# A change to a kernel

A Trainium2 kernel in raw Bass. Each change is traced through the code before it is run; then its result is given, and at the end why.

## The inputs

From the reference program:

~~~python
kernel_name = 'mk_adaln_d1_jaxref_r8_8c77eb'
~~~

The reference program's inputs, by name, type and shape:

~~~text
L0_attn_x: float32 [4, 512, 128]
L0_attn_Wd_q_w: float32 [128, 64]
L0_attn_Wd_q_b: float32 [64]
L0_attn_Wu_q_w: float32 [64, 128]
L0_attn_Wu_q_b: float32 [128]
L0_attn_Wq_r_w: float32 [64, 128]
L0_attn_Wq_r_b: float32 [128]
L0_attn_Wk_r_w: float32 [128, 128]
L0_attn_Wk_r_b: float32 [128]
L0_attn_Wd_kv_w: float32 [128, 64]
L0_attn_Wd_kv_b: float32 [64]
L0_attn_Wu_k_w: float32 [64, 128]
L0_attn_Wu_k_b: float32 [128]
L0_attn_Wu_v_w: float32 [64, 128]
L0_attn_Wu_v_b: float32 [128]
L0_attn_Wo_w: float32 [128, 128]
L0_attn_Wo_b: float32 [128]
L0_ffn_Wqkv: float32 [6, 128, 3072]
L0_ffn_q_scale: float32 [6, 64]
L0_ffn_k_scale: float32 [6, 64]
L0_ffn_Wo: float32 [6, 1024, 128]
L0_ffn_ln_g: float32 [6, 128]
L0_ffn_ln_b: float32 [6, 128]
L0_ffn_W1: float32 [6, 128, 682]
L0_ffn_b1: float32 [6, 682]
L0_ffn_W2: float32 [6, 341, 128]
L0_ffn_b2: float32 [6, 128]
L0_c: float32 [4, 128]
L0_wmod: float32 [128, 768]
~~~

## The kernel

This version passes the check below. Parts that the changes do not touch are left out, as marked.

~~~python
import itertools
from contextlib import ExitStack
import numpy as np
import concourse.bass as bass
from concourse import mybir
F32 = mybir.dt.float32
F32R = mybir.dt.float32r
BF16 = mybir.dt.bfloat16
# ... lines 9 to 14 stand in the diff
AH, AD = 16, 8
AQ = 64
AG = 4
NG = AH // AG
DEPTH, H, DH, WIN = 6, 16, 64, 32
INNER = H * DH
HP = H // 2
NWIN = T // WIN
DI = int(D * 4 * 2 / 3)
DI_CHUNKS = [(c, min(P, DI - c)) for c in range(0, DI, P)]
NC = len(DI_CHUNKS)
EPS = 1e-5
# ... lines 27 to 33 stand in the diff
LT = 2 * B * UT
LB = 2 * B * TT
NT = DEPTH * LT
NB = DEPTH * LB
LAG = GT + 4
# ... lines 39 to 51 left out
        self.engine, self.passed = engine, {}
    def wait_ge(self, sem, value):
        if value > self.passed.get(sem.name, 0):
            self.passed[sem.name] = value
            self.engine.wait_ge(sem, value)
class Ring:
# ... lines 58 to 60 left out
    def take(self, by, *step):
        self.turn[step] = len(self.order)
        self.order.append(step)
        self.counts[by] = self.nth[step] = self.counts.get(by, 0) + 1
        self.by[step] = by
    def bank(self, *step):
        return self.banks[self.turn[step] % len(self.banks)]
    def fills(self, *step):
        return self.filled
    def empties(self, *step):
        return self.emptied[self.by[step]]
    def full(self, *step):
        return self.filled, self.turn[step] + 1
    def empty(self, *step):
        return self.empties(*step), self.nth[step]
    def free(self, *step):
        k = self.turn[step] - len(self.banks)
        return self.empty(*self.order[k]) if k >= 0 else (self.filled, 0)
def order_a():
    steps = [("mod",)]
    def prepare(b):
        for step in (("xT", b), ("norm", b), ("hT", b), ("ct", b, 0), ("ct", b, 1)):
# ... lines 83 to 101 left out
        for step in (("oT", b), ("proj", b), ("norm2", b)):
# ... lines 103 to 105 left out
    for _ in prepare(0):
        pass
    for _ in maxima(0, 0):
# ... lines 109 to 143 left out
        for _ in later:
            pass
        finishing = finish(b)
    for _ in finishing:
        pass
    return steps
def tile(n):
    i, n = divmod(n, LT)
    k, j = divmod(n, UT)
    return i, k // 2, k % 2, j // MU, (k % 2) * MU + j % MU
# ... lines 154 to 159 left out
def order_b():
    steps = [("split", *FIRST[0]), ("load", *FIRST[2]), ("split", *FIRST[1]), ("load", *FIRST[3])]
    steps += [("load_wo", 0, 0), ("load_wo", 0, 1), ("load_w2", 0), ("shift_parts", 0)]
    side = {}
    def at(n, *step):
        side.setdefault(n, []).append(step)
    for i in range(DEPTH):
        for b in range(B):
            n, f = i * LB + (b + 1) * BATCH, i * B + b
# ... lines 169 to 179 stand in the diff
        for half in range(2):
            m = n - 2 - (1 - half) * (TT - 1)
            at(m, "load", i + 1, "v", half)
            at(m + 1, "split", i + 1, "v", half)
            at(n + 1 - (1 - half) * TT, "load_wo", i + 1, half)
            for which in range(2):
                m = n - UT - (1 - half) * UT // 2 + which
                at(m, "load", i + 1, which, half)
                at(m + 1, "split", i + 1, which, half)
            m = n + 1 + 3 + NC + half
            at(m, "load", i + 1, "w1", half)
            at(m + 1, "split", i + 1, "w1", half)
# ... lines 192 to 197 stand in the diff
                steps.append(("norm_parts", n // GT - 1))
            if (n + 1) % (2 * UT) == 0 and n + 1 < NT:
# ... lines 200 to 207 stand in the diff
            if n % 2 == 1 and n < NT:
                steps.append(("swap", n - 1))
            if n % GT == 1 and GT < n <= NT + 1:
                steps.append(("norms", n // GT - 1))
            if n % GT == 3 and GT < n <= NT + 3:
                steps.append(("norm_rows", n // GT - 1))
            yield
    def aside(n):
        steps.extend(side.pop(n, []))
# ... lines 217 to 243 stand in the diff
            steps.append(("split", *FIRST[k]))
            if k + 2 < len(FIRST):
                steps.append(("load", *FIRST[k + 2]))
    for _ in attention():
# ... lines 248 to 251 left out
def build(nc, a, out):
    ctx = ExitStack()
    sem = lambda name: ctx.enter_context(nc.semaphore(name))
    def sb(scope, name, shape, dt=F32):
        return scope.enter_context(nc.sbuf_tensor(name, shape, dt))
    psum = ctx.enter_context(nc.psum_tensor("psum", [P, 8, 512], F32))
    bank = lambda i: psum[:, i, :]
# ... lines 259 to 261 left out
    ident = sb(ctx, "ident", [P, P])
    vecs = sb(ctx, "vecs", [P, NVEC])
    xT = sb(ctx, "xT", [P, B, T])
    rT = sb(ctx, "rT", [P, B, T])
    mod = sb(ctx, "mod", [P, 6, B])
    stats = sb(ctx, "stats", [P, TT, 6])
# ... lines 268 to 273 stand in the diff
    sa = ExitStack()
    x0 = sb(sa, "x0", [P, B * TT, P])
    cT = sb(sa, "cT", [P, B])
    sig = sb(sa, "sig", [P, B])
# ... lines 278 to 310 left out
    sa.close()
# ... lines 312 to 318 stand in the diff
    wv_hi = sb(ctx, "wv_hi", [P, 2, WCH], F32R)
    wv_lo = sb(ctx, "wv_lo", [P, 2, WCH], F32R)
    wo = sb(ctx, "wo", [P, HP, D])
# ... lines 322 to 355 stand in the diff
               0: lambda h: (wqk_hi[:, 0, h, :], wqk_lo[:, 0, h, :]),
# ... lines 357 to 360 left out
    for step in plan_a:
        nth_a[step] = sum(s[0] == step[0] for s in nth_a) + 1
        if step[0] in ("xT", "hT", "ct", "spread", "oT", "rT"):
            bank_a.take("act", *step)
        if step[0] in ("mod", "rope", "v", "pack", "maxima", "pack_m", "divide", "proj", "norm2"):
# ... lines 366 to 372 left out
    s_stats, s_mv, s_std, s_rstd, s_xn = (sem(f"s_{n}") for n in ("stats", "mv", "std", "rstd", "xn"))
# ... lines 374 to 391 left out
    bank_b = ring("b", (5, 6, 7))
# ... lines 393 to 404 stand in the diff
            bank_n.take("dve", *step)
# ... lines 406 to 409 left out
    s_cb = sem("s_constants_b_loaded")
# ... lines 411 to 413 left out
    s_fill_p, s_fill_d = sem("s_fills_pool"), sem("s_fills_dve")
    s_split_d, s_split_p = sem("s_split_dve"), sem("s_split_pool")
    s_xhi, s_xlo = sem("s_xs_hi"), sem("s_xs_lo")
# ... lines 417 to 432 stand in the diff
    def split_done(i, kind, half):
# ... lines 434 to 449 left out
    def tensor(engine):
        pe = Once(engine)
        def transpose_tiles(into, src):
            for t in range(TT):
                m = engine.transpose(into[:, t * P:(t + 1) * P], src(t), ident[:, :])
            return m
# ... lines 456 to 460 left out
        for step in plan_a:
            kind, *k = step
            if bank_a.turn.get(step) is not None:
                bk, fills = bank_a.bank(*step), bank_a.fills(*step)
# ... lines 465 to 565 left out
        for step in plan_b:
            kind, *k = step
            if step in bank_b.turn:
                bk, fills = bank_b.bank(*step), bank_b.fills(*step)
            if kind == "heads":
                n, = k
                i, b, half, which, m_ = tile(n)
# ... lines 573 to 596 stand in the diff
                pe.wait_ge(s_parts, g + 1)
                pe.wait_ge(*bank_n.free(*step))
                for t in range(TT):
                    m = engine.transpose(into[0:4 * GT, t * P:(t + 1) * P], rn2[:, t, :], ident[:, :])
                m.then_inc(bank_n.fills(*step), 1)
# ... lines 602 to 608 left out
            elif kind == "scores":
                n, = k
                _, _, half, t = where(n)
# ... lines 612 to 616 left out
                    pe.wait_ge(*bank_n.empty("scale", scaled_tile(n, j)))
# ... lines 618 to 626 left out
            elif kind == "values":
                n, = k
                i, b, half, t = where(n)
                pe.wait_ge(*split_done(i, "v", half))
# ... lines 631 to 665 stand in the diff
                    m = engine.matmul(bk[:, 0:P], wo[:, half * MU + j, :], onT[:, j, :], start=j == 0, stop=j == MU - 1)
                m.then_inc(fills, 1)
            elif kind == "token_major":
                f, = k
                pe.wait_ge(s_xs, 2 * (f + 1))
                pe.wait_ge(*bank_b.free(*step))
# ... lines 672 to 678 stand in the diff
                f, c = k
                c0, n = DI_CHUNKS[c]
                c0 += DI if kind == "gate" else 0
                pe.wait_ge(s_hlo, f + 1)
                pe.wait_ge(*split_done(f // B, "w1", 0))
# ... lines 684 to 702 left out
    def last_norm(step):
        norms = [s for s in plan_a[:plan_a.index(step)] if s[0] in ("norm", "norm2")]
# ... lines 705 to 709 left out
    def vector(engine):
# ... lines 711 to 729 left out
        for step in plan_a:
# ... lines 731 to 820 left out
            elif kind == "proj":
# ... lines 822 to 828 left out
                engine.tensor_tensor(xT[:, b, :], xT[:, b, :], yT[:, :], ALU.add).then_inc(s_x1, 1)
            elif kind == "norm2":
                dve.wait_ge(*bank_a.full(*step))
# ... lines 832 to 838 stand in the diff
                bk, empties = bank_b.bank(*step), bank_b.empties(*step)
            if kind == "split":
                if splits.index(step[1:]) < NFIRST:
                    hi_, lo_ = w_parts[k[1]](k[2])
                    w_ = w_raw[:, loads.index(step[1:]) % 2, 0:hi_.shape[1]]
# ... lines 844 to 847 left out
            elif kind == "shift_parts":
                f, = k
                for j, (rows, late) in enumerate(halves):
                    hi_, lo_ = (w_[rows, f % 2, WIN + late:] for w_ in (xs_hi, xs_lo))
                    dve.wait_ge(s_xhi, 2 * f + j + 1)
# ... lines 853 to 880 stand in the diff
                slot, nb, r_ = n % (2 * GT), bank_n.bank(*step), n // (2 * UT)
                dve.wait_ge(s_fill_d, 1)
                dve.wait_ge(s_rot, n + 1)
                dve.wait_ge(s_scb, (r_ - 1) * BATCH + half * TT + TT)
                dve.wait_ge(*bank_n.full(*step))
                if which == 0:
                    for hp in range(2):
                        s_ = slice(64 * hp, 64 * hp + 64)
# ... lines 889 to 891 left out
                else:
                    engine.tensor_tensor(kT[:, m_, WIN:], u[:, slot, :], nb, ALU.mult).then_inc(bank_n.empties(*step), 1)
            elif kind == "scores":
                n, = k
                sv = bank(4).rearrange("p (k j) -> p k j", j=2 * WIN)
                mb = smax[:, :].rearrange("p (k o) -> p k o", o=1).broadcast_to([P, HU, 2 * WIN])
# ... lines 898 to 928 stand in the diff
                r_ = rT[:, b, t * P:(t + 1) * P].rearrange("p (w s q) -> p w s q", w=2, s=2)
                if half:
                    dve.wait_ge(*bank_b.empty("product", n - TT))
                dve.wait_ge(*bank_b.full(*step))
                engine.tensor_tensor(r_, bk[:, 0:P].rearrange("p (s w q) -> p w s q", w=2, s=2), r_,
# ... lines 934 to 952 stand in the diff
                engine.tensor_tensor(hn_lo[:, :], hn, hn_hi[:, :].bitcast(F32), ALU.subtract).then_inc(s_hlo, 1)
            elif kind == "up":
                f, c = k
                n = DI_CHUNKS[c][1]
                dve.wait_ge(s_hlo, f + 1)
                if f:
                    dve.wait_ge(*bank_b.full("down", f - 1))
# ... lines 960 to 966 stand in the diff
                engine.scalar_tensor_tensor(out=rT[:, f % B, :], in0=bk, scalar=vec(("b2", f // B)), in1=rT[:, f % B, :],
                                            op0=ALU.add, op1=ALU.add).then_inc(empties, 1)
            elif kind == "write_out":
                b, = k
                dve.wait_ge(*bank_b.empty("down", (DEPTH - 1) * B + b))
                engine.scalar_tensor_tensor(out=xT[:, b, :], in0=rT[:, b, :], scalar=mod[:, 5, b:b + 1], in1=xT[:, b, :],
                                            op0=ALU.mult, op1=ALU.add).then_inc(s_y, 1)
    def scalar(engine):
        act = Once(engine)
        act.wait_ge(s_const, 32)
        for step in plan_a:
            kind, *k = step
            if bank_a.turn.get(step) is not None:
                bk, empties = bank_a.bank(*step), bank_a.empties(*step)
# ... lines 981 to 990 left out
            elif kind == "hT":
# ... lines 992 to 996 left out
                engine.activation(hT[:, :], bk, ACT.Identity, bias=mod[:, 0, b:b + 1],
                                  scale=mod[:, 1, b:b + 1]).then_inc(empties, 1)
            elif kind == "ct":
# ... lines 1000 to 1003 left out
                engine.activation((ctq, ctkv)[n][:, :], bk[0:AQ, :], ACT.Identity,
                                  bias=vec(("b_dq", "b_dkv")[n], AQ)).then_inc(empties, 1)
# ... lines 1006 to 1016 left out
            elif kind == "exps":
# ... lines 1018 to 1021 left out
                engine.activation(pT[:, half, hh, :, :], psum[:, 2 * (e % 2):2 * (e % 2) + 2, :], ACT.Exp,
                                  scale=1.0 / float(np.sqrt(np.float32(AH + AQ + AQ)))).then_inc(s_exp, 1)
# ... lines 1024 to 1032 left out
            elif kind == "rT":
# ... lines 1034 to 1036 left out
                engine.activation(rT[:, b, :], bk, ACT.Identity, bias=mod[:, 3, b:b + 1],
                                  scale=mod[:, 4, b:b + 1]).then_inc(empties, 1)
        act.wait_ge(*end_a)
        for step in plan_b:
            kind, *k = step
            if step in bank_b.turn:
                bk, empties = bank_b.bank(*step), bank_b.empties(*step)
            if kind == "shift_parts":
# ... lines 1045 to 1048 left out
                if f >= B:
                    act.wait_ge(*bank_b.empty("down", f - B))
                for rows, late in halves:
                    engine.copy(xs_hi[rows, f % 2, WIN + late:], rT[rows, f % B, 0:T - late]).then_inc(s_xhi, 1)
            elif kind == "heads":
                n, = k
# ... lines 1055 to 1072 stand in the diff
                    act.wait_ge(*bank_n.full("scale", (g - 2) * GT + GT - 1))
                act.wait_ge(*bank_n.full(*step))
# ... lines 1075 to 1107 stand in the diff
                act.wait_ge(*bank_b.full(*step))
                engine.copy(onT[:, :, :].rearrange("p k c -> p (k c)"), bk).then_inc(empties, 1)
            elif kind == "shifted":
# ... lines 1111 to 1118 stand in the diff
                f, = k
                if f:
                    act.wait_ge(*bank_b.full("feature_major", f - 1))
# ... lines 1122 to 1127 stand in the diff
                    act.wait_ge(*bank_b.full("down", f - 1))
                act.wait_ge(*bank_b.full(*step))
                engine.activation(hn, bk, ACT.Identity, bias=vec(("b", f // B)), scale=vec(("g", f // B))).then_inc(empties, 1)
                if f:
                    act.wait_ge(*bank_b.full("up", f - 1, NC - 1))
                act.wait_ge(*bank_b.empty(*step))
                engine.copy(hn_hi[:, :], hn).then_inc(s_hhi, 1)
# ... lines 1135 to 1144 stand in the diff
                act.wait_ge(*bank_b.full(*step))
                engine.copy(xn_all, bk).then_inc(empties, 1)
    def gpsimd(engine):
        pool = Once(engine)
        engine.memset(epsc[:, :], EPS).then_inc(s_fill, 1)
        engine.memset(vtok[:, :, :, :, :], 0.0).then_inc(s_fill, 1)
        engine.memset(mx[:, :, :], 0.0).then_inc(s_fill, 1)
# ... lines 1152 to 1158 stand in the diff
        pool.wait_ge(s_const, 32)
        pool.wait_ge(s_cb, 64)
        engine.tensor_copy(selr[:, :, :].rearrange("k g p -> k (g p)"), u[0:4 * GT, 0, :]).then_inc(s_fill_p, 1)
# ... lines 1162 to 1169 stand in the diff
                if splits.index(step[1:]) >= NFIRST:
                    i, w, half = k
                    hi_, lo_ = w_parts[w](half)
                    w_ = w_raw[:, loads.index(step[1:]) % 2, 0:hi_.shape[1]]
                    pool.wait_ge(*raw_loaded(*k))
                    if w == "v":
                        pool.wait_ge(*bank_b.full("values", last_unit(i - 1, half)))
                    elif w == "w1":
                        pool.wait_ge(*bank_b.full("up", i * B - 1, NC - 1))
                    else:
                        pool.wait_ge(s_heads, last_heads(i - 1, w, half) + 1)
# ... lines 1181 to 1186 stand in the diff
                pool.wait_ge(*swapped_in(n))
                engine.tensor_tensor(swapped[:, s_, :], swapped[:, s_, :], tabs[:, 2 * which + 1, :],
                                     ALU.mult).then_inc(s_sin, 1)
# ... lines 1190 to 1212 stand in the diff
            k_ = loads.index((i, w, half))
            src = a["w1"][i, :, half * DI:(half + 1) * DI] if w == "w1" else \
                a["wqkv"][i, :, (2 if w == "v" else w) * INNER + half * WCH:][:, 0:WCH]
            if k_ >= 2:
                sp.wait_ge(*split_done(*loads[k_ - 2]))
# ... lines 1218 to 1237 left out
        sp.wait_ge(*end_a)
        load(*FIRST[0])
# ... lines 1240 to 1246 stand in the diff
            if kind == "load":
                load(*k)
# ... lines 1249 to 1261 left out
            elif kind == "swap":
                n, = k
                r_, s_ = n % NRAW, n % NSWAP
                sp.wait_ge(s_raw, n + 2)
                sp.wait_ge(s_rot, n - 2)
                for hp in range(2):
                    for half in range(2):
# ... lines 1269 to 1279 stand in the diff
                sp.wait_ge(*bank_b.empty("values", n))
                engine.dma_start(v0[WIN:P, n % 2, :, :], now[0:P - WIN, :, :]).then_inc(s_v0[n % 2], 16)
            elif kind == "write_out":
# ... lines 1283 to 1293 left out
def constants():
# ... lines 1295 to 1324 left out
    sc = np.concatenate([sc, sc], -1)
    inv = (f(1.0) / sc).astype(f)
    s2 = np.where(np.arange(DH) < DH // 2, -1, 1).astype(f)
# ... lines 1328 to 1337 stand in the diff
        for hp in range(2):
            for part in range(2):
                selr[8 * part + 2 * k + hp, k, 64 * hp:64 * hp + 64] = 1
# ... lines 1341 to 1391 left out
~~~

## The check

Each version is built for the chip and then run in the instruction-level simulator with its race detector on. The run must end, and the outputs must be finite and agree with the reference within bounds. A version can fail by a data race, a semaphore race, a deadlock, NaN or inf, wrong values, a read of memory that it has not written, or a refusal by the build. The simulator fills memory that was never written with NaN and refuses most reads of bytes that still belong to an earlier tile. The race detector takes semaphore waits and drains, with what follows from them, as order. Queue order serves between TensorE's matmuls and transposes, except in the row-tile case below; on another engine it does not order a compute instruction's write after an earlier compute instruction's read, whatever the distance. It also counts as data races, when nothing orders them, two engines on one PSUM bank and 32-partition quadrant, reads included; two matmuls from different row tiles of one tiling mode into one bank and quadrant; and two Pool instructions in which different Q7 cores both read or both write the same 16 partitions, the cores being counted from each operand's start partition. A wait on an engine's compute instruction covers its earlier compute instructions. Most reads of SBUF or PSUM bytes last written under another tensor's name are refused, padding included.

## Change 1, to the kernel above

~~~diff
--- before.py
+++ after.py
@@ -9,6 +9,7 @@
 ALU = mybir.AluOpType
 ACT = mybir.ActivationFunctionType
 AX_X = mybir.AxisListType.X
+AX_XY = mybir.AxisListType.XY
 P = 128
 B, T, D = 4, 512, 128
 TT = T // P
@@ -27,7 +28,8 @@
 NEG = -1e30
 GT = 4
 WCH = INNER // 2
-NRAW, NSWAP = 4, 4
+NRAW, NSWAP, NSQ = 4, 4, 4
+SC = 32
 HU = H // 2
 MU = HU // 2
 UT = 2 * MU
@@ -169,11 +171,12 @@
             for k, name in ((0, "shifted"), (1, "token_major"), (2, "statistics"), (2.5, "scaled"), (3, "feature_major")):
                 at(n + k, name, f)
             for c in range(NC):
-                at(n + 4 + c, "gate", f, c)
-                at(n + 4 + c, "up", f, c)
-            at(n + 4 + NC, "down", f)
+                at(n + 4, "gate", f, c)
+            for c in range(NC):
+                at(n + 5 + c / 2, "up", f, c)
+            at(n + 3 + NC, "down", f)
             if i == DEPTH - 1:
-                at(n + 5 + NC, "write_out", b)
+                at(n + 4 + NC, "write_out", b)
         if i + 1 == DEPTH:
             break
         n = (i + 1) * LB
@@ -192,6 +195,8 @@
         at(n + 2 + 3 + NC, "load_w2", i + 1)
     def project():
         for n in range(NT + LAG):
+            if n % GT == 0 and 1 <= n <= NT:
+                steps.append(("square_sums", n // GT - 1))
             if n >= LAG:
                 steps.append(("scale", n - LAG))
             if n % GT == 3 and GT < n <= NT + 3:
@@ -200,8 +205,6 @@
                 steps.append(("shift_parts", (n + 1) // (2 * UT)))
             if n < NT:
                 steps.append(("heads", n))
-            if 1 <= n <= NT:
-                steps.append(("square_sums", n - 1))
             if n % 2 == 0 and 4 <= n < NT + 4:
                 steps.append(("rotate", n - 4))
                 steps.append(("rotate", n - 3))
@@ -217,27 +220,30 @@
     def attention():
         steps.append(("values", 0))
         steps.append(("scores", 0))
+        steps.append(("sums", 0))
+        steps.append(("blocks", 0))
+        steps.append(("move", 0))
+        steps.append(("scores", 1))
+        steps.append(("sums", 1))
         for n in range(NB):
-            steps.append(("transposes", n, 0))
-            steps.append(("transposes", n, 1))
-            if n:
-                steps.append(("output", n - 1))
             yield
             if n + 1 < NB:
-                steps.append(("scores", n + 1))
+                steps.append(("blocks", n + 1))
+            if n + 2 < NB:
+                steps.append(("scores", n + 2))
+            steps.append(("apply", n))
+            if n + 1 < NB:
+                steps.append(("move", n + 1))
             aside(n - 0.5)
-            steps.append(("apply", n, 0))
             yield
             if n + 1 < NB:
                 steps.append(("values", n + 1))
-            if n:
-                steps.append(("product", n - 1))
-            steps.append(("apply", n, 1))
+            if n + 2 < NB:
+                steps.append(("sums", n + 2))
+            steps.append(("product", n))
             aside(n)
-        steps.append(("output", NB - 1))
-        steps.append(("product", NB - 1))
     projecting = project()
-    for n in range(2 * UT + 1):
+    for n in range(2 * UT + 5):
         next(projecting)
         k = 2 + n // 2
         if n % 2 == 0 and k < len(FIRST):
@@ -268,6 +274,7 @@
     mv = sb(ctx, "mv", [P, TT, 2])
     rstd = sb(ctx, "rstd", [P, TT])
     epsc = sb(ctx, "epsc", [P, 1])
+    zeroc = sb(ctx, "zeroc", [P, 1])
     xn = sb(ctx, "xn", [P, TT, P])
     vec = lambda key, n=P: vecs[0:n, VEC[key]:VEC[key] + 1]
     xn_all = xn[:, :, :].rearrange("p t d -> p (t d)")
@@ -312,7 +319,7 @@
     identb = sb(ctx, "identb", [P, P], BF16)
     masks = sb(ctx, "masks", [P, 2, 512], BF16)
     tabs = sb(ctx, "tabs", [P, 4, T])
-    pairsel = sb(ctx, "pairsel", [P, GT, 2 * GT])
+    pairsel = sb(ctx, "pairsel", [P, SC])
     w_raw = sb(ctx, "w_raw", [P, 2, WCH])
     wqk_hi = sb(ctx, "wqk_hi", [P, 2, 2, WCH], F32R)
     wqk_lo = sb(ctx, "wqk_lo", [P, 2, 2, WCH], F32R)
@@ -322,34 +329,35 @@
     w1_hi = sb(ctx, "w1_hi", [P, 2 * DI], F32R)
     w1_lo = sb(ctx, "w1_lo", [P, 2 * DI], F32R)
     w2 = sb(ctx, "w2", [P, NC, D])
-    xs = sb(ctx, "xs", [P, T])
     xs_hi = sb(ctx, "xs_hi", [P, 2, WIN + T], F32R)
     xs_lo = sb(ctx, "xs_lo", [P, 2, WIN + T], F32R)
     raw = sb(ctx, "raw", [P, NRAW, T])
     swapped = sb(ctx, "swapped", [P, NSWAP, T])
-    sq = sb(ctx, "sq", [P, 2, T])
+    sq = sb(ctx, "sq", [P, NSQ, T])
     u = sb(ctx, "u", [P, 2 * GT, T])
-    nsq = sb(ctx, "nsq", [2 * GT, T])
-    rn = sb(ctx, "rn", [P, 2, TT, 2 * GT])
-    mhalf = sb(ctx, "mhalf", [P, TT * 2 * GT])
+    nsq = sb(ctx, "nsq", [P, T])
+    mhalf = sb(ctx, "mhalf", [P, TT])
+    rq = sb(ctx, "rq", [P, 3, TT * 2 * GT])
+    shiftn = sb(ctx, "shiftn", [P, TT])
     rn2 = sb(ctx, "rn2", [P, TT, 4 * GT])
+    rn_x, rn_y, rn_t = (rq[:, j, :] for j in range(3))
     rnT = sb(ctx, "rnT", [4 * GT, 2, T], F32R)
     selr = sb(ctx, "selr", [4 * GT, GT, P], F32R)
     qz = sb(ctx, "qz", [P, HP, NWIN, 2, WIN])
     kT = sb(ctx, "kT", [P, HP, WIN + T])
-    v1 = sb(ctx, "v1", [P, 2, HU, DH + 1])
-    v0 = sb(ctx, "v0", [P, 2, HU, DH + 1])
+    v1 = sb(ctx, "v1", [P, 2, HU, DH])
+    v0 = sb(ctx, "v0", [P, 2, HU, DH])
     smax = sb(ctx, "smax", [P, HU])
     sdiff = sb(ctx, "sdiff", [P, HU, 2 * WIN])
-    px = sb(ctx, "px", [P, HU, P])
-    pxT = sb(ctx, "pxT", [P, HU, P])
+    px = sb(ctx, "px", [P, 2, HU, WIN])
+    pt = sb(ctx, "pt", [P, 2, HU, WIN])
+    pxT = sb(ctx, "pxT", [P, 2, 2, HU, WIN])
     rd = sb(ctx, "rd", [P, HU])
-    on = sb(ctx, "on", [P, HU, DH])
     onT = sb(ctx, "onT", [P, MU, P])
     hn_hi = sb(ctx, "hn_hi", [P, T], F32R)
     hn_lo = sb(ctx, "hn_lo", [P, T], F32R)
-    gel = sb(ctx, "gel", [P, T])
     hid = sb(ctx, "hid", [P, NC, T])
+    xs = hid[:, 1, :]
     hn = hid[:, 0, :]
     w_parts = {"v": lambda h: (wv_hi[:, h, :], wv_lo[:, h, :]),
                "w1": lambda h: (w1_hi[:, h * DI:(h + 1) * DI], w1_lo[:, h * DI:(h + 1) * DI]),
@@ -393,12 +401,10 @@
     bank_n = ring("n", (3,))
     loads, splits = [FIRST[0], FIRST[1]], []
     for step in plan_b:
-        if step[0] in ("values", "output", "token_major", "feature_major", "gate", "write_out"):
+        if step[0] in ("values", "apply", "token_major", "feature_major", "gate", "write_out"):
             bank_b.take("act", *step)
-        if step[0] in ("apply", "product", "up", "down"):
+        if step[0] in ("product", "up", "down"):
             bank_b.take("dve", *step)
-        if step[0] == "transposes":
-            bank_b.take(("act", "dve")[step[2]], *step)
         if step[0] == "norm_rows":
             bank_n.take("act", *step)
         if step[0] in ("norms", "scale"):
@@ -417,16 +423,16 @@
     s_heads, s_raw, s_sq, s_cos = sem("s_heads"), sem("s_raw"), sem("s_sq"), sem("s_cos")
     s_swap = [sem(f"s_swap{k}") for k in range(NSWAP // 2)]
     s_sin, s_rot = sem("s_sin"), sem("s_rotated")
-    s_ssum, s_nsq, s_pow = sem("s_square_sums"), sem("s_nsq"), sem("s_rnorm")
-    s_rhi, s_parts = sem("s_rn_hi"), sem("s_rn_parts")
+    s_ssum, s_nsq, s_ln, s_y0 = sem("s_square_sums"), sem("s_nsq"), sem("s_ln"), sem("s_rnorm_guess")
+    s_newton, s_parts = sem("s_rnorm_op"), sem("s_rn_parts")
     s_scb, s_smax, s_sdiff, s_px = sem("s_scores"), sem("s_smax"), sem("s_sdiff"), sem("s_px")
+    s_sum, s_pn, s_pt, s_pxT = sem("s_prob_sums"), sem("s_pn"), sem("s_pt"), [sem("s_pxT_even"), sem("s_pxT_odd")]
     s_v0z = sem("s_v0_zeros")
     s_v0 = [sem("s_v0_even"), sem("s_v0_odd")]
     s_rd = sem("s_rd")
     s_xs = sem("s_xs")
-    s_statsb, s_mvb, s_var, s_rstdb, s_xnb = (sem(f"s_{n}_b") for n in ("stats", "mv", "var", "rstd", "xn"))
+    s_statsb, s_mvb, s_var, s_rstdb, s_nmr, s_xnb = (sem(f"s_{n}_b") for n in ("stats", "mv", "var", "rstd", "nmr", "xn"))
     s_hn, s_hhi, s_hlo = sem("s_hn"), sem("s_hn_hi"), sem("s_hn_lo")
-    s_gel = sem("s_gel")
     s_y = sem("s_y")
     s_out = sem("s_out")
     NFIRST = len(FIRST)
@@ -573,24 +579,24 @@
                 cols = slice((m_ % MU) * P, (m_ % MU + 1) * P)
                 pe.wait_ge(s_xlo, 2 * (i * B + b + 1))
                 pe.wait_ge(*split_done(i, which, half))
+                pe.wait_ge(s_cos, n - 1)
                 pe.wait_ge(s_sq, n - 1)
                 mm3(bank(n % 2), (wqk_hi[:, which, half, cols], wqk_lo[:, which, half, cols]),
                     (xs_hi[:, b % 2, WIN:], xs_lo[:, b % 2, WIN:])).then_inc(s_heads, 1)
             elif kind == "square_sums":
-                n, = k
-                pe.wait_ge(s_sq, n + 1)
-                pe.wait_ge(s_nsq, n // GT)
-                engine.matmul(bank(2)[0:2 * GT, :], pairsel[:, n % GT, :], sq[:, n % 2, :], start=n % GT == 0,
-                              stop=n % GT == GT - 1).then_inc(s_ssum, 1)
+                g, = k
+                pe.wait_ge(s_sq, GT * (g + 1))
+                pe.wait_ge(s_nsq, g)
+                for j in range(GT):
+                    m = engine.matmul(bank(2)[SC * j:SC * (j + 1), :], pairsel[:, :], sq[:, (GT * g + j) % NSQ, :],
+                                      start=True, stop=True)
+                m.then_inc(s_ssum, 1)
             elif kind == "norms":
                 g, = k
                 into = bank_n.bank(*step)
                 pe.wait_ge(s_nsq, g + 1)
                 pe.wait_ge(*bank_n.free(*step))
-                for t in range(TT):
-                    m = engine.transpose(into[:, t * 2 * GT:(t + 1) * 2 * GT], nsq[:, t * P:(t + 1) * P],
-                                         ident[0:2 * GT, 0:2 * GT])
-                m.then_inc(bank_n.fills(*step), 1)
+                transpose_tiles(into, lambda t: nsq[:, t * P:(t + 1) * P]).then_inc(bank_n.fills(*step), 1)
             elif kind == "norm_rows":
                 g, = k
                 into = bank_n.bank(*step)
@@ -631,35 +637,24 @@
                 pe.wait_ge(*bank_b.free(*step))
                 mm3(bk, [p_[:, b % 2, WIN + t * P:WIN + (t + 1) * P] for p_ in (xs_hi, xs_lo)],
                     [w_[:, half, :] for w_ in (wv_hi, wv_lo)]).then_inc(fills, 1)
-            elif kind == "transposes":
-                n, q = k
-                pe.wait_ge(s_px, 2 * n + 2)
-                pe.wait_ge(*bank_b.free(*step))
-                transpose_tiles(bk, lambda t: px[:, 4 * q + t, :]).then_inc(fills, 1)
             elif kind == "apply":
-                n, g = k
-                pe.wait_ge(*bank_b.empty("transposes", n, g))
-                pe.wait_ge(*bank_b.empty("values", n))
+                n, = k
+                pe.wait_ge(s_pxT[n % 2], 128 * (n // 2 + 1))
                 pe.wait_ge(s_v0z, n // TT + 1)
                 pe.wait_ge(*v0_loaded(n))
+                pe.wait_ge(*bank_b.empty("values", n))
                 pe.wait_ge(*bank_b.free(*step))
-                for h in range(4):
-                    j, hp = divmod(4 * g + h, 2)
+                for j in range(MU):
                     for s_ in range(2):
-                        m = engine.matmul(bk[64 * s_:64 * s_ + 64, h * (DH + 1):(h + 1) * (DH + 1)],
-                                          pxT[:, 2 * j + s_, hp * 64:hp * 64 + 64],
-                                          (v1 if s_ else v0)[:, n % 2, 4 * g + h, :], start=True, stop=True)
+                        for hp in range(2):
+                            m = engine.matmul(bk[64 * hp:64 * hp + 64, (2 * j + s_) * 64:(2 * j + s_) * 64 + 64],
+                                              (v1 if s_ else v0)[:, n % 2, 2 * j + hp, :], pxT[:, hp, :, 2 * j + s_, :],
+                                              start=True, stop=True)
                 m.then_inc(fills, 1)
-            elif kind == "output":
-                n, = k
-                pe.wait_ge(*bank_b.empty("apply", n, 0))
-                pe.wait_ge(*bank_b.empty("apply", n, 1))
-                pe.wait_ge(*bank_b.free(*step))
-                transpose_tiles(bk, lambda t: on[:, 2 * t:2 * t + 2, :].rearrange("p h d -> p (h d)")).then_inc(fills, 1)
             elif kind == "product":
                 n, = k
                 i, b, half, t = where(n)
-                pe.wait_ge(*bank_b.empty("output", n))
+                pe.wait_ge(*bank_b.empty("apply", n))
                 pe.wait_ge(s_wo[half], 16 * (i + 1))
                 pe.wait_ge(*bank_b.free(*step))
                 for j in range(MU):
@@ -672,7 +667,7 @@
                 transpose_tiles(bk, lambda t: xs[:, t * P:(t + 1) * P]).then_inc(fills, 1)
             elif kind == "feature_major":
                 f, = k
-                pe.wait_ge(s_xnb, TT * (f + 1))
+                pe.wait_ge(s_xnb, f + 1)
                 pe.wait_ge(*bank_b.free(*step))
                 transpose_tiles(bk, lambda t: xn[:, t, :]).then_inc(fills, 1)
             elif kind in ("gate", "up"):
@@ -832,7 +827,7 @@
                 normalise(step, lambda t: bk[:, t * P:(t + 1) * P]).then_inc(empties, 1)
         dve.wait_ge(*end_a)
         engine.memset(qz[:, :, :, :, :], 0.0).then_inc(s_fill_d, 1)
-        engine.memset(px[:, :, :], 0.0).then_inc(s_fill_d, 1)
+        engine.memset(pxT[:, :, :, :, :], 0.0).then_inc(s_fill_d, 1)
         for step in plan_b:
             kind, *k = step
             if step in bank_b.turn:
@@ -853,28 +848,22 @@
                     engine.tensor_tensor(lo_, rT[rows, f % B, 0:T - late], hi_.bitcast(F32), ALU.subtract).then_inc(s_xlo, 1)
             elif kind == "heads":
                 n, = k
-                which, slot = tile(n)[3], n % (2 * GT)
+                i, _, _, which, _ = tile(n)
+                slot = n % (2 * GT)
                 dve.wait_ge(s_cb, 64)
                 dve.wait_ge(s_fill_p, 6)
                 if n >= 2 * GT:
                     dve.wait_ge(*bank_n.empty("scale", n - 2 * GT))
-                dve.wait_ge(s_raw, n + 1)
-                engine.tensor_tensor(u[:, slot, :], raw[:, n % NRAW, :], tabs[:, 2 * which, :], ALU.mult).then_inc(s_cos, 1)
+                dve.wait_ge(s_heads, n + 1)
+                engine.scalar_tensor_tensor(out=u[:, slot, :], in0=bank(n % 2), scalar=vec(("ks" if which else "qs", i)),
+                                            in1=tabs[:, 2 * which, :], op0=ALU.mult, op1=ALU.mult).then_inc(s_cos, 1)
             elif kind == "norms":
                 g, = k
-                dve.wait_ge(s_parts, g - 1)
+                x_ = bank_n.bank(*step).rearrange("p (t k r) -> p t k r", t=TT, r=SC)[:, :, :, 0:2]
+                dve.wait_ge(s_parts, g)
                 dve.wait_ge(*bank_n.full(*step))
-                engine.tensor_scalar(rn[:, g % 2, :, :].rearrange("p t h -> p (t h)"), bank_n.bank(*step)[:, 0:TT * 2 * GT],
-                                     1e-24, None, ALU.max).then_inc(bank_n.empties(*step), 1)
-            elif kind == "norm_parts":
-                g, = k
-                r_hi, r_lo = rn2[:, :, 0:2 * GT], rn2[:, :, 2 * GT:]
-                dve.wait_ge(s_pow, g + 1)
-                if g:
-                    dve.wait_ge(*bank_n.full("norm_rows", g - 1))
-                engine.tensor_copy(r_hi.bitcast(F32R), rn[:, g % 2, :, :]).then_inc(s_rhi, 1)
-                dve.wait_ge(s_rhi, g + 1)
-                engine.tensor_tensor(r_lo, rn[:, g % 2, :, :], r_hi, ALU.subtract).then_inc(s_parts, 1)
+                engine.tensor_scalar(rn_x.rearrange("p (t k r) -> p t k r", t=TT, r=2), x_, 1e-24, None,
+                                     ALU.max).then_inc(bank_n.empties(*step), 1)
             elif kind == "scale":
                 n, = k
                 _, _, half, which, m_ = tile(n)
@@ -898,31 +887,21 @@
                 dve.wait_ge(s_scb, n + 1)
                 engine.tensor_reduce(smax[:, :], sv, AX_X, ALU.max).then_inc(s_smax, 1)
                 dve.wait_ge(s_smax, n + 1)
-                dve.wait_ge(s_px, 2 * n)
+                dve.wait_ge(s_px, n)
                 engine.tensor_tensor(sdiff[:, :, :], sv, mb, ALU.subtract).then_inc(s_sdiff, 1)
-            elif kind == "transposes":
-                n, q = k
-                if q == 1:
-                    if n:
-                        dve.wait_ge(*bank_b.full("apply", n - 1, 1))
-                    dve.wait_ge(*bank_b.full(*step))
-                    for hp in range(2):
-                        m = engine.tensor_copy(
-                            pxT[:, 4:8, hp * 64:hp * 64 + 64].rearrange("p k (w q) -> p k w q", w=2),
-                            bk.rearrange("p (k w h q) -> p k w h q", w=2, h=2, q=WIN)[:, :, :, hp, :])
-                    m.then_inc(empties, 1)
-            elif kind == "apply":
-                n, g = k
-                hs = slice(4 * g, 4 * g + 4)
-                ov = bk[:, 0:4 * (DH + 1)].rearrange("p (h d) -> p h d", d=DH + 1)
-                dve.wait_ge(*bank_b.full(*step))
-                engine.reciprocal(rd[:, hs], ov[:, :, DH]).then_inc(s_rd, 1)
-                dve.wait_ge(s_rd, 2 * n + g + 1)
+            elif kind == "sums":
+                n, = k
+                dve.wait_ge(s_px, n + 1)
+                engine.tensor_reduce(rd[:, :], px[:, :, :, :].rearrange("p b k j -> p k b j"), AX_XY, ALU.add).then_inc(s_sum, 1)
+                dve.wait_ge(s_sum, n + 1)
+                engine.reciprocal(rd[:, :], rd[:, :]).then_inc(s_rd, 1)
+            elif kind == "blocks":
+                n, = k
                 if n:
-                    dve.wait_ge(*bank_b.full("output", n - 1))
-                engine.tensor_tensor(on[:, hs, :], ov[:, :, 0:DH],
-                                     rd[:, hs].rearrange("p (h o) -> p h o", o=1).broadcast_to([P, 4, DH]),
-                                     ALU.mult).then_inc(empties, 1)
+                    dve.wait_ge(s_pxT[(n - 1) % 2], 128 * ((n - 1) // 2 + 1))
+                dve.wait_ge(s_pn, n + 1)
+                engine.transpose(pt[:, :, :, :].rearrange("p b k q -> p (b k q)"),
+                                 px[:, :, :, :].rearrange("p b k q -> p (b k q)")).then_inc(s_pt, 1)
             elif kind == "product":
                 n, = k
                 i, b, half, t = where(n)
@@ -934,19 +913,13 @@
                                      ALU.add).then_inc(empties, 1)
             elif kind == "statistics":
                 f, = k
-                dve.wait_ge(s_xnb, TT * f)
+                dve.wait_ge(s_xnb, f)
                 dve.wait_ge(*bank_b.empty("token_major", f))
                 for t in range(TT):
                     engine.bn_stats(stats[:, t, :], xn[:, t, :]).then_inc(s_statsb, 1)
                 dve.wait_ge(s_statsb, TT * (f + 1))
                 for t in range(TT):
                     engine.bn_aggr(mv[:, t, :], stats[:, t, :]).then_inc(s_mvb, 1)
-            elif kind == "scaled":
-                f, = k
-                dve.wait_ge(s_rstdb, f + 1)
-                for t in range(TT):
-                    engine.tensor_scalar(xn[:, t, :], xn[:, t, :], mv[:, t, 0:1], rstd[:, t:t + 1], ALU.subtract,
-                                         ALU.mult).then_inc(s_xnb, 1)
             elif kind == "feature_major":
                 f, = k
                 dve.wait_ge(s_hhi, f + 1)
@@ -960,7 +933,7 @@
                 dve.wait_ge(*bank_b.empty("gate", f, c))
                 dve.wait_ge(*bank_b.full(*step))
                 engine.scalar_tensor_tensor(out=hid[0:n, c, :], in0=bk[0:n, :], scalar=vec(("b1a", f // B, c), n),
-                                            in1=gel[0:n, :], op0=ALU.add, op1=ALU.mult).then_inc(empties, 1)
+                                            in1=hid[0:n, c, :], op0=ALU.add, op1=ALU.mult).then_inc(empties, 1)
             elif kind == "down":
                 f, = k
                 dve.wait_ge(*bank_b.full(*step))
@@ -1055,18 +1028,22 @@
                 i, _, _, which, _ = tile(n)
                 if n >= NRAW:
                     act.wait_ge(*swapped_in(n - NRAW))
-                act.wait_ge(s_cos, n - NRAW + 1)
                 act.wait_ge(s_heads, n + 1)
                 engine.mul(raw[:, n % NRAW, :], bank(n % 2), vec(("ks" if which else "qs", i))).then_inc(s_raw, 1)
-                act.wait_ge(s_ssum, n - 1)
-                engine.activation(sq[:, n % 2, :], bank(n % 2), ACT.Square).then_inc(s_sq, 1)
+                act.wait_ge(s_ssum, (n - NSQ) // GT + 1)
+                engine.activation(sq[:, n % NSQ, :], bank(n % 2), ACT.Square).then_inc(s_sq, 1)
             elif kind == "square_sums":
-                n, = k
-                if n % GT == GT - 1:
-                    if n >= GT:
-                        act.wait_ge(*bank_n.full("norms", n // GT - 1))
-                    act.wait_ge(s_ssum, n + 1)
-                    engine.copy(nsq[:, :], bank(2)[0:2 * GT, :]).then_inc(s_nsq, 1)
+                g, = k
+                if g:
+                    act.wait_ge(*bank_n.full("norms", g - 1))
+                act.wait_ge(s_ssum, g + 1)
+                engine.copy(nsq[:, :], bank(2)).then_inc(s_nsq, 1)
+            elif kind == "norms":
+                g, = k
+                act.wait_ge(*bank_n.empty(*step))
+                engine.activation(rn_y, rn_x, ACT.Ln).then_inc(s_ln, 1)
+                act.wait_ge(s_ln, g + 1)
+                engine.activation(rn_y, rn_y, ACT.Exp, scale=-0.5).then_inc(s_y0, 1)
             elif kind == "norm_rows":
                 g, = k
                 if g >= 2:
@@ -1075,33 +1052,21 @@
                 engine.copy(rnT[:, g % 2, :], bank_n.bank(*step)[0:4 * GT, :]).then_inc(bank_n.empties(*step), 1)
             elif kind == "scores":
                 n, = k
-                act.wait_ge(s_fill_d, 2)
-                if n:
-                    act.wait_ge(*bank_b.full("transposes", n - 1, 1))
+                act.wait_ge(s_pt, n)
                 act.wait_ge(s_sdiff, n + 1)
-                for w_ in range(2):
-                    r_ = slice(64 * w_, 64 * w_ + 64)
-                    engine.activation(px[r_, :, r_], sdiff[r_, :, :], ACT.Exp, scale=8.0).then_inc(s_px, 1)
+                engine.activation(px[:, :, :, :].rearrange("p b k j -> p k b j"),
+                                  sdiff[:, :, :].rearrange("p k (b j) -> p k b j", b=2), ACT.Exp,
+                                  scale=8.0).then_inc(s_px, 1)
             elif kind == "values":
                 n, = k
-                act.wait_ge(s_fill_p, 9)
+                act.wait_ge(s_fill_p, 8)
                 if n:
                     act.wait_ge(*v0_loaded(n - 1))
                 if n >= 2:
-                    act.wait_ge(*bank_b.full("apply", n - 2, 1))
+                    act.wait_ge(*bank_b.full("apply", n - 2))
                 act.wait_ge(*bank_b.full(*step))
-                engine.copy(v1[:, n % 2, :, 0:DH], bk.rearrange("p (h d) -> p h d", d=DH)).then_inc(empties, 1)
-            elif kind == "transposes":
-                n, q = k
-                if q == 0:
-                    if n:
-                        act.wait_ge(*bank_b.full("apply", n - 1, 1))
-                    act.wait_ge(*bank_b.full(*step))
-                    for hp in range(2):
-                        m = engine.copy(pxT[:, 0:4, hp * 64:hp * 64 + 64].rearrange("p k (w q) -> p k w q", w=2),
-                                        bk.rearrange("p (k w h q) -> p k w h q", w=2, h=2, q=WIN)[:, :, :, hp, :])
-                    m.then_inc(empties, 1)
-            elif kind == "output":
+                engine.copy(v1[:, n % 2, :, :], bk.rearrange("p (h d) -> p h d", d=DH)).then_inc(empties, 1)
+            elif kind == "apply":
                 n, = k
                 if n:
                     act.wait_ge(*bank_b.full("product", n - 1))
@@ -1111,8 +1076,9 @@
                 f, = k
                 act.wait_ge(s_fill_p, 4)
                 if f:
-                    act.wait_ge(*bank_b.full("token_major", f - 1))
+                    act.wait_ge(*bank_b.full("down", f - 1))
                 act.wait_ge(*bank_b.empty("product", f * BATCH + BATCH - 1))
+                engine.copy(xs[64:P, 0:1], zeroc[64:P, :])
                 for rows, late in halves:
                     engine.copy(xs[rows, late:], rT[rows, f % B, 0:T - late]).then_inc(s_xs, 1)
             elif kind == "token_major":
@@ -1122,6 +1088,13 @@
                 act.wait_ge(s_out, 16 * (f - (DEPTH - 1) * B))
                 act.wait_ge(*bank_b.full(*step))
                 engine.copy(xn_all, bk).then_inc(empties, 1)
+            elif kind == "scaled":
+                f, = k
+                act.wait_ge(s_nmr, f + 1)
+                for t in range(TT):
+                    m = engine.activation(xn[:, t, :], xn[:, t, :], ACT.Identity, bias=shiftn[:, t:t + 1],
+                                          scale=rstd[:, t:t + 1])
+                m.then_inc(s_xnb, 1)
             elif kind == "feature_major":
                 f, = k
                 if f:
@@ -1135,10 +1108,11 @@
             elif kind == "gate":
                 f, c = k
                 n = DI_CHUNKS[c][1]
-                if c or f:
-                    act.wait_ge(*bank_b.empty("up", *((f, c - 1) if c else (f - 1, NC - 1))))
+                if f:
+                    act.wait_ge(*bank_b.full("down", f - 1))
+                act.wait_ge(s_hlo, f + 1)
                 act.wait_ge(*bank_b.full(*step))
-                engine.activation(gel[0:n, :], bk[0:n, :], ACT.Gelu, bias=vec(("b1g", f // B, c), n)).then_inc(empties, 1)
+                engine.activation(hid[0:n, c, :], bk[0:n, :], ACT.Gelu, bias=vec(("b1g", f // B, c), n)).then_inc(empties, 1)
             elif kind == "write_out":
                 b, = k
                 act.wait_ge(*bank_b.full("feature_major", (DEPTH - 1) * B + b))
@@ -1152,7 +1126,7 @@
         pool.wait_ge(s_fill, 2)
         engine.memset(vtok[:, :, :, :, AD:AD + 1], 1.0).then_inc(s_fill, 1)
         pool.wait_ge(*end_a)
-        engine.memset(xs[:, 0:1], 0.0).then_inc(s_fill_p, 1)
+        engine.memset(zeroc[:, :], 0.0).then_inc(s_fill_p, 1)
         engine.memset(xs_hi[:, :, 0:WIN + 1].bitcast(F32), 0.0).then_inc(s_fill_p, 1)
         engine.memset(xs_lo[:, :, 0:WIN + 1].bitcast(F32), 0.0).then_inc(s_fill_p, 1)
         engine.memset(kT[:, :, 0:WIN], 0.0).then_inc(s_fill_p, 1)
@@ -1162,8 +1136,7 @@
         engine.tensor_copy(masks[:, :, :], u[:, 1:3, :]).then_inc(s_fill_p, 1)
         engine.tensor_copy(identb[:, :], ident[:, :]).then_inc(s_fill_p, 1)
         engine.memset(mhalf[:, :], -0.5).then_inc(s_fill_p, 1)
-        engine.memset(v1[:, :, :, DH:DH + 1], 1.0).then_inc(s_fill_p, 1)
-        pool.wait_ge(s_fill_p, 9)
+        pool.wait_ge(s_fill_p, 8)
         for step in plan_b:
             kind, *k = step
             if kind == "split":
@@ -1181,6 +1154,11 @@
                     engine.tensor_copy(hi_, w_).then_inc(s_split_p, 1)
                     pool.wait_ge(*split_begun(*k))
                     engine.tensor_tensor(lo_, w_, hi_.bitcast(F32), ALU.subtract).then_inc(s_split_p, 1)
+            elif kind == "sums":
+                n, = k
+                pool.wait_ge(s_rd, n + 1)
+                r_ = rd[:, :].rearrange("p (b k j) -> p b k j", b=1, j=1).broadcast_to([P, 2, HU, WIN])
+                engine.tensor_tensor(px[:, :, :, :], px[:, :, :, :], r_, ALU.mult).then_inc(s_pn, 1)
             elif kind == "rotate":
                 n, = k
                 which, slot, s_ = tile(n)[3], n % (2 * GT), n % NSWAP
@@ -1190,23 +1168,39 @@
                 pool.wait_ge(s_sin, n + 1)
                 pool.wait_ge(s_cos, n + 1)
                 engine.tensor_tensor(u[:, slot, :], u[:, slot, :], swapped[:, s_, :], ALU.add).then_inc(s_rot, 1)
-            elif kind == "norms":
+            elif kind == "norm_parts":
                 g, = k
-                r_ = rn[:, g % 2, :, :].rearrange("p t h -> p (t h)")
-                pool.wait_ge(*bank_n.empty(*step))
-                engine.tensor_tensor(r_, r_, mhalf[:, :], ALU.pow).then_inc(s_pow, 1)
+                r_hi, r_lo = rn2[:, :, 0:2 * GT], rn2[:, :, 2 * GT:]
+                r_ = rn_t.rearrange("p (t h) -> p t h", t=TT)
+                pool.wait_ge(s_y0, g + 1)
+                engine.scalar_tensor_tensor(out=rn_t, in0=rn_x, scalar=-0.5, in1=rn_y, op0=ALU.mult,
+                                            op1=ALU.mult).then_inc(s_newton, 1)
+                pool.wait_ge(s_newton, 4 * g + 1)
+                engine.tensor_tensor(rn_t, rn_t, rn_y, ALU.mult).then_inc(s_newton, 1)
+                pool.wait_ge(s_newton, 4 * g + 2)
+                engine.scalar_tensor_tensor(out=rn_t, in0=rn_t, scalar=1.5, in1=rn_y, op0=ALU.add,
+                                            op1=ALU.mult).then_inc(s_newton, 1)
+                pool.wait_ge(s_newton, 4 * g + 3)
+                if g:
+                    pool.wait_ge(*bank_n.full("norm_rows", g - 1))
+                engine.tensor_copy(r_hi.bitcast(F32R), r_).then_inc(s_newton, 1)
+                pool.wait_ge(s_newton, 4 * g + 4)
+                engine.tensor_tensor(r_lo, r_, r_hi, ALU.subtract).then_inc(s_parts, 1)
             elif kind == "values":
                 n, = k
                 if n % TT == 0:
                     if n >= 2:
-                        pool.wait_ge(*bank_b.full("apply", n - 2, 1))
+                        pool.wait_ge(*bank_b.full("apply", n - 2))
                     engine.memset(v0[0:WIN, n % 2, :, :], 0.0).then_inc(s_v0z, 1)
             elif kind == "statistics":
                 f, = k
                 pool.wait_ge(s_mvb, TT * (f + 1))
                 engine.tensor_scalar(rstd[:, :], mv[:, :, 1], EPS, None, ALU.add).then_inc(s_var, 1)
                 pool.wait_ge(s_var, f + 1)
-                engine.tensor_tensor(rstd[:, :], rstd[:, :], mhalf[:, 0:TT], ALU.pow).then_inc(s_rstdb, 1)
+                engine.tensor_tensor(rstd[:, :], rstd[:, :], mhalf[:, :], ALU.pow).then_inc(s_rstdb, 1)
+                pool.wait_ge(s_rstdb, f + 1)
+                engine.scalar_tensor_tensor(out=shiftn[:, :], in0=mv[:, :, 0], scalar=-1.0, in1=rstd[:, :], op0=ALU.mult,
+                                            op1=ALU.mult).then_inc(s_nmr, 1)
     def sync(engine):
         sp = Once(engine)
         def load(i, w, half):
@@ -1240,7 +1234,7 @@
         load(*FIRST[1])
         engine.dma_start(u[:, 1:3, :], a["masks"]).then_inc(s_cb, 16)
         engine.dma_start(tabs[:, :, :], a["tabs"]).then_inc(s_cb, 16)
-        engine.dma_start(pairsel[:, :, :], a["pairsel"]).then_inc(s_cb, 16)
+        engine.dma_start(pairsel[:, :], a["pairsel"]).then_inc(s_cb, 16)
         engine.dma_start(u[0:4 * GT, 0, :], a["selr"].rearrange("k g p -> k (g p)")).then_inc(s_cb, 16)
         for step in plan_b:
             kind, *k = step
@@ -1269,11 +1263,24 @@
                         f, t_ = 64 * hp + 32 * half, 64 * hp + 32 * (1 - half)
                         engine.dma_start(swapped[t_:t_ + 32, s_:s_ + 2, :],
                                          raw[f:f + 32, r_:r_ + 2, :]).then_inc(s_swap[s_ // 2], 16)
+            elif kind == "move":
+                n, = k
+                if n:
+                    sp.wait_ge(*bank_b.full("apply", n - 1))
+                else:
+                    sp.wait_ge(s_fill_d, 2)
+                sp.wait_ge(s_pt, n + 1)
+                for w_ in range(2):
+                    for hp in range(2):
+                        for kb in range(2):
+                            f, t_ = 64 * w_ + 32 * hp, 64 * w_ + 32 * kb
+                            engine.dma_start(pxT[t_:t_ + 32, hp, w_, :, :],
+                                             pt[f:f + 32, kb, :, :]).then_inc(s_pxT[n % 2], 16)
             elif kind == "values":
                 n, = k
                 now, last = v1[:, n % 2, :, :], v1[:, 1 - n % 2, :, :]
                 if n >= 2:
-                    sp.wait_ge(*bank_b.full("apply", n - 2, 1))
+                    sp.wait_ge(*bank_b.full("apply", n - 2))
                 if n % TT:
                     sp.wait_ge(*bank_b.empty("values", n - 1))
                     engine.dma_start(v0[0:WIN, n % 2, :, :], last[P - WIN:P, :, :]).then_inc(s_v0[n % 2], 16)
@@ -1328,10 +1335,9 @@
     two = lambda z: np.tile(z.astype(f).T, (2, 1))
     c["tabs"] = np.ascontiguousarray(np.stack([two(np.cos(fr) * sc), two(np.sin(fr) * sc * s2),
                                                two(np.cos(fr) * inv), two(np.sin(fr) * inv * s2)], axis=1))
-    pairsel = np.zeros((P, 4, 8), f)
-    for k in range(4):
-        pairsel[0:64, k, 2 * k] = 1
-        pairsel[64:, k, 2 * k + 1] = 1
+    pairsel = np.zeros((P, SC), f)
+    pairsel[0:64, 0] = 1
+    pairsel[64:, 1] = 1
     c["pairsel"] = pairsel
     selr = np.zeros((16, 4, P), f)
     for k in range(4):
~~~

### Trace

1. Hunks in order, without judgement.
- Constants: adds AX_XY, NSQ=4, SC=32.
- order_b: gates move to n+4, ups to n+5+c/2, down to n+3+NC. square_sums becomes one step per group. attention uses sums, blocks, move and a single apply per n.
- Buffers: zeroc, pairsel [P,32], sq with 4 slots, nsq [P,T], rq, shiftn, px, pt, pxT. xs becomes hid[:,1,:]; gel, on and rn go.
- Rings and semaphores: apply is taken by act; s_ln, s_y0, s_newton, s_sum, s_pn, s_pt, s_pxT and s_nmr are new.
- PE: heads also waits on s_cos; four column-tile matmuls go to bank 2; norms transposes 128 rows; apply emits transposed output.
- DVE: heads reads bank(n%2) directly; new sums and blocks.
- ACT: the s_cos wait leaves heads; the Ln/Exp guess and scaled are added.
- Pool: px multiply, Newton step, shiftn. Sync: move. Constants: pairsel.

2. Square sums. For g=0, PE waits s_sq>=4 and writes bank 2, partitions 0:32, 32:64, 64:96 and 96:128, from sq slots 0..3. Does each start clear a neighbour's bits? The Trainium skill's PSUM page puts the zero region at bank × quadrant written, so the four are separate, and none accumulates later. All use the same 128 rows, so no second row tile is involved. ACT heads 4 waits s_ssum >= (4-4)//4+1 = 1 before slot 0 is rewritten; heads 3 waits 0. The step square_sums(0) precedes heads(4) in the plan, so no cycle arises. Bank 2 is reused at g only after s_nsq>=g. Closed.

3. Norm layout. nsq row 32k+r transposes to column t*128+32k+r. x_ splits it as (t k r) with r=32 and takes 0:2, so rn_x index is 8t+2k+r, which matches selr's 8*part+2k+hp. Columns 2..31 of pairsel are zeros, so the spare rows are written and finite.

4. Single-buffered rq. DVE norms g waits s_parts>=g, which is after Pool's last read of rn_t for g-1. ACT writes rn_y after bank_n.empty of that DVE op, hence also after Pool's reads. The Pool chain waits 4g+1, 4g+2, 4g+3, 4g+4 between its dependent operations. The result is y(1.5-0.5xy²), which is right. Whether Pool takes scalar_tensor_tensor the Trainium skill does not say; nothing printed rejects it.

5. Heads, bank by bank. PE for n writes bank(n%2) and increments s_heads. ACT runs `act.wait_ge(s_heads, n + 1)`, then `engine.mul(raw[:, n % NRAW, :], bank(n % 2), ...)`, then Square from the same bank. DVE formerly waited `s_raw, n + 1` and read raw from SBUF. It now runs `dve.wait_ge(s_heads, n + 1)` and `scalar_tensor_tensor(... in0=bank(n % 2) ...)`. What keeps ACT's two reads apart from DVE's one?
- n=0, bank 0, 128 partitions: ACT needs s_heads>=1. DVE needs s_cb>=64, s_fill_p>=6, s_heads>=1. Neither names s_raw, s_sq or s_cos, and the constants finish without any ACT heads work.
- n=8, a middle trip: DVE adds bank_n.empty("scale", 0); ACT adds swapped_in(4) and s_ssum>=2. These concern older tiles. heads 8 on ACT and on DVE stay unordered.
- n=NT-1: the same waits with larger numbers.
The PE waits `s_cos, n - 1` and `s_sq, n - 1` protect only the next write to that bank two tiles later. ACT's former wait on s_cos, at `n - NRAW + 1`, named only older tiles and is deleted, so no reverse order exists either.

6. Is a read beside a read harmless? The PSUM page says the collision covers ScalarE-read with VectorE-read on one bank × quadrant, and the check counts reads as well. Both engines cover all four quadrants of bank 0 or 1. The suspicion stands: an unordered pair for every tile.

7. Attention. ACT exp n waits s_pt>=n and s_sdiff. DVE sums waits s_px, then s_sum before the in-place reciprocal. Pool multiplies after s_rd and raises s_pn, and blocks waits on it. The reuse of rd at n+1 goes through s_px n+2, which follows s_pt n+1 and so Pool's read. move n issues 8 DMAs of 16, i.e. 128; apply waits 128*(n//2+1) on its parity's semaphore. move n waits for apply n-1 to be full, so pxT is not overwritten early.

8. The pxT layout: pt[64w+32hp.., kb, k, q] goes to partitions 64w+32kb of pxT[:, hp, w]. Reading [:, hp, :, 2j+s_, :] gives 64 queries; the blocks off the window diagonal stay zero from the DVE memset, covered by s_fill_d>=2 before move 0. Output goes to 64hp partitions, with columns (2j+s_)*64, at most 512.

9. MLP. DI is 341, NC is 3. xs sits in hid[:,1,:]; shifted waits for down f-1. Gates 0..2 write hid after s_hlo, which follows the reads of hn. ups run at n+5, n+5.5 and n+6, and down follows at n+6. zeroc is written by Pool before s_fill_p>=4. The xs row 0:1 copy and the `late` copy touch different columns. Fine.

10. Space: sq grows by 4 KiB and pt adds 2 KiB, while px, on, gel and xs give back 8 KiB. Not at risk.

11. Weighing: the heads reads of banks 0 and 1 by ACT and DVE share only the s_heads release, from tile 0 on, and this holds on every schedule. A Pool instruction refusal is only possible. The forecast is a PSUM bank conflict reported by the race detector at the heads step.

Verdict before the run: it fails with a data race (chance of passing: 4 in 100).

### Result

The version was refused by the build.

~~~text
ValueError: I-27494: Engine Pool is invalid for TensorScalarPtr instruction. Must be DVE. A scalar_tensor_tensor runs only on the Vector engine (DVE), and the compiler refuses the program. Use nc.vector.scalar_tensor_tensor
  line 1395, in kernel: build(nc, aps, out)
  line 1298, in build: block.gpsimd(gpsimd)
  line 1176, in gpsimd: engine.scalar_tensor_tensor(out=rn_t, in0=rn_x, scalar=-0.5, in1=rn_y, op0=ALU.mult,
~~~

## Trying a fix

The message refuses a `scalar_tensor_tensor` on Pool: it may run only on DVE. Line 1176 is the first one in `norm_parts`, with `out=rn_t, in0=rn_x, scalar=-0.5, in1=rn_y`. Change 1 moved this work to Pool, where the kernel before had only `tensor_tensor` with `ALU.pow`. The same slip stands twice more: the step with `scalar=1.5`, and `shiftn` in `statistics`. The repair can express the same arithmetic in instructions that Pool already runs, with a wait between dependent ones. Keeping it on Pool leaves the handshakes with ACT and DVE alone. Steps 5 and 6 of the trace name a separate fault that the refusal hid: ACT and DVE both read `bank(n % 2)` after `s_heads`, with nothing between them. DVE needs a wait on `s_sq` at `n + 1`, which covers both ACT reads.

~~~diff
--- before.py
+++ after.py
@@ -856,4 +856,5 @@
                     dve.wait_ge(*bank_n.empty("scale", n - 2 * GT))
                 dve.wait_ge(s_heads, n + 1)
+                dve.wait_ge(s_sq, n + 1)
                 engine.scalar_tensor_tensor(out=u[:, slot, :], in0=bank(n % 2), scalar=vec(("ks" if which else "qs", i)),
                                             in1=tabs[:, 2 * which, :], op0=ALU.mult, op1=ALU.mult).then_inc(s_cos, 1)
@@ -1174,16 +1175,16 @@
                 r_ = rn_t.rearrange("p (t h) -> p t h", t=TT)
                 pool.wait_ge(s_y0, g + 1)
-                engine.scalar_tensor_tensor(out=rn_t, in0=rn_x, scalar=-0.5, in1=rn_y, op0=ALU.mult,
-                                            op1=ALU.mult).then_inc(s_newton, 1)
-                pool.wait_ge(s_newton, 4 * g + 1)
+                engine.tensor_tensor(rn_t, rn_x, rn_y, ALU.mult).then_inc(s_newton, 1)
+                pool.wait_ge(s_newton, 5 * g + 1)
                 engine.tensor_tensor(rn_t, rn_t, rn_y, ALU.mult).then_inc(s_newton, 1)
-                pool.wait_ge(s_newton, 4 * g + 2)
-                engine.scalar_tensor_tensor(out=rn_t, in0=rn_t, scalar=1.5, in1=rn_y, op0=ALU.add,
-                                            op1=ALU.mult).then_inc(s_newton, 1)
-                pool.wait_ge(s_newton, 4 * g + 3)
+                pool.wait_ge(s_newton, 5 * g + 2)
+                engine.tensor_scalar(rn_t, rn_t, -0.5, 1.5, ALU.mult, ALU.add).then_inc(s_newton, 1)
+                pool.wait_ge(s_newton, 5 * g + 3)
+                engine.tensor_tensor(rn_t, rn_t, rn_y, ALU.mult).then_inc(s_newton, 1)
+                pool.wait_ge(s_newton, 5 * g + 4)
                 if g:
                     pool.wait_ge(*bank_n.full("norm_rows", g - 1))
                 engine.tensor_copy(r_hi.bitcast(F32R), r_).then_inc(s_newton, 1)
-                pool.wait_ge(s_newton, 4 * g + 4)
+                pool.wait_ge(s_newton, 5 * g + 5)
                 engine.tensor_tensor(r_lo, r_, r_hi, ALU.subtract).then_inc(s_parts, 1)
             elif kind == "values":
@@ -1197,9 +1198,9 @@
                 pool.wait_ge(s_mvb, TT * (f + 1))
                 engine.tensor_scalar(rstd[:, :], mv[:, :, 1], EPS, None, ALU.add).then_inc(s_var, 1)
-                pool.wait_ge(s_var, f + 1)
+                engine.tensor_scalar(shiftn[:, :], mv[:, :, 0], -1.0, None, ALU.mult).then_inc(s_var, 1)
+                pool.wait_ge(s_var, 2 * (f + 1))
                 engine.tensor_tensor(rstd[:, :], rstd[:, :], mhalf[:, :], ALU.pow).then_inc(s_rstdb, 1)
                 pool.wait_ge(s_rstdb, f + 1)
-                engine.scalar_tensor_tensor(out=shiftn[:, :], in0=mv[:, :, 0], scalar=-1.0, in1=rstd[:, :], op0=ALU.mult,
-                                            op1=ALU.mult).then_inc(s_nmr, 1)
+                engine.tensor_tensor(shiftn[:, :], shiftn[:, :], rstd[:, :], ALU.mult).then_inc(s_nmr, 1)
     def sync(engine):
         sp = Once(engine)
~~~

Pool then issues only `tensor_scalar`, `tensor_tensor` and copies here. `s_newton` rises by five per group and `s_var` by two per `statistics`, and the waits match. The formula stays y(1.5-0.5xy²). The wait on `s_sq` names the same step of the plan, so it should close no cycle. The risks are a two-operation `tensor_scalar` on Pool, which nothing printed shows there, and a further fault in the new attention path that the refusal hid. Chance of passing: 77 in 100.

The patched version deadlocked.

~~~text
DeadlockException: Deadlock detected!
simulate(): machine quiescent with 32 timeline(s) still parked — deadlock:
  core 0 I-16943: parked on SemWait { wait: SyncWait { sync_type: semaphore, id: 139, ant_name: Some("s_xs_hi"), wait_mode: sem_ge_imm, wait_value: Some(5), wait_reg: None }, receive_overhead_ns: 7 }
  core 0 I-16945: parked on DeviceAcquire { device: Engine { engine: DVE, component: WAIT_STAGE }, role: OTHER, parts: DeviceParts { mask: 65535, mode: 0 } }
  core 0 I-16948: parked on DeviceAcquire { device: Engine { engine: DVE, component: WAIT_STAGE }, role: OTHER, parts: DeviceParts { mask: 65535, mode: 0 } }
  core 0 I-2245: parked on DeviceAcquire { device: Engine { engine: PE, component: WAIT_STAGE }, role: OTHER, parts: DeviceParts { mask: 65535, mode: 0 } }
[cut]
~~~

### A second try, on top of the first

The refusal is gone, and a deadlock that it hid shows; the message is cut. DVE wants `s_xs_hi` at 5, which is `shift_parts` 2, planned at project turn 31. It refills slot 0 of `xs_hi`, read by `values` 0 to 7, so ACT likely waits there, in left-out lines, for `values` 7. Turns before attention grew from 17 to 21, so `values` 7, planned at n=6 as `n + 1`, now follows turn 34 instead of 30. ACT waits for PE work behind its own step. Going back to 17 fails: `scores` 4 now stands at n=2 and needs `scale` 15 of turn 23, so at least 19 turns are needed. A repair takes 19 and plans `values` one unit earlier, which puts `values` 7 after turn 30.

~~~diff
--- before.py
+++ after.py
@@ -220,4 +220,5 @@
     def attention():
         steps.append(("values", 0))
+        steps.append(("values", 1))
         steps.append(("scores", 0))
         steps.append(("sums", 0))
@@ -237,6 +238,6 @@
             aside(n - 0.5)
             yield
-            if n + 1 < NB:
-                steps.append(("values", n + 1))
+            if n + 2 < NB:
+                steps.append(("values", n + 2))
             if n + 2 < NB:
                 steps.append(("sums", n + 2))
@@ -244,5 +245,5 @@
             aside(n)
     projecting = project()
-    for n in range(2 * UT + 5):
+    for n in range(2 * UT + 3):
         next(projecting)
         k = 2 + n // 2
~~~

`values` 7 then precedes `shift_parts` 2, and `scores` 4 follows `scale` 15 in the same turn's wake. `values` n+2 needs `apply` n, already planned in the first half, so two slots of `v1` and `v0` suffice. The next layer's first `split` at n=21 falls after turn 62, before `heads` 64. The margins are one turn or none, the ACT wait is inferred, and a race or wrong value in the attention path may still be hidden. Chance of passing: 72 in 100.

The patched version passed the check.

The two patches hold three repairs: the Pool rewrite, the wait on `s_sq` and the new plan. The pass confirms them together; the first two, run without the third, removed the refusal and then deadlocked. The race was never reported by a run, and the patched version was not run on a chip. ACT's wait for `values` 7 remains a guess at left-out lines, though the pass fits it. The patch cures the fault and keeps the change's design. It gives up two of the added turns before attention, and the overlap of DVE's `heads` read with ACT's.

## Why change 1 failed

The rule that decides the refusal comes from the message: a `scalar_tensor_tensor` runs only on the Vector engine. Before the change, Pool's printed compute calls were `tensor_tensor`, `tensor_scalar`, `tensor_copy` and `memset`, so the rule was never met.

The deadlock has a second rule. Each engine walks its plan in order, so a step must not wait for work that cannot be reached before the step itself is done. A wait for another engine's work planned behind the step is not enough for a deadlock; the cycle must close. Here PE comes to `heads` 32 before `values` 7, and `heads` 32 waits for `s_xlo` at 6, which DVE's `shift_parts` 2 raises only after ACT's `shift_parts` 2. Before the change the shorter warm-up protected this: `values` 7 was planned before `shift_parts` 2.

On a chip. The build refuses this version, so no program exists and nothing reaches a chip.

The trace in hindsight. Step 4 met the faulty line and closed it with "nothing printed rejects it", so legality was assumed from the absence of a rule. Step 1 listed `shiftn` among Pool's changes, but no step asked whether Pool accepts that call. The printed code gave a hint: apart from the added calls, every printed `scalar_tensor_tensor` is in `vector`. Knowing the engine rule settles it.

Step 11 ranked the refusal as "only possible" below a race, although a refused build leaves nothing to simulate.

The deadlock was missed as well. Step 1 left out the new warm-up, `range(2 * UT + 5)`, and step 7 checked the attention buffers without placing `values` and `scores` against the turns of `project`. Counting those turns would have shown `values` 7 slipping behind `shift_parts` 2.

The race of steps 5 and 6 is supported by the code and the PSUM page, but no run reported it. The patched version does not have it: DVE's wait on `s_sq` at `n + 1` comes after both ACT reads.

To carry over. When a change adds an instruction to an engine's stream, settle whether that engine accepts it before tracing races: a `scalar_tensor_tensor` issued on Pool is refused by the build. When a change shifts one part of a plan against another, recount the turns, and where a step now waits for work planned behind it, check that this work does not in turn need the waiting step.
